# A change to a kernel

A Trainium2 kernel in raw Bass. Each change is traced through the code before it is run; then its result is given, and at the end why.

## The inputs

From the reference program:

~~~python
kernel_name = 'mk_adaln_ffn_d2_seqx_r4_59dd1c'
~~~

The reference program's inputs, by name, type and shape:

~~~text
x: float32 [8, 256, 512]
itok_Bx257_0_4111: int32 [8, 257]
itok_B_37_3939: int32 [8]
itok_B_0_6: int32 [8]
L0_cond_Wq: float32 [512, 512]
L0_cond_Wk: float32 [256, 512]
L0_cond_Wv: float32 [256, 512]
L0_cond_Wo: float32 [512, 512]
L0_cond_q_norm_scale: float32 [64]
L0_cond_k_norm_scale: float32 [64]
L0_cond_k_blocks: float32 [4112, 4, 16, 64]
L0_cond_v_blocks: float32 [4112, 4, 16, 64]
L0_ffn_gate_w: float32 [8, 512]
L0_ffn_W: float32 [512, 512]
L0_ffn_atoms: float32 [64, 4096]
L0_ffn_expert_atom_weights: float32 [8, 64]
L0_ffn_importance: float32 [8, 4096]
L0_ffn_mask_idx: int32 [4096]
L1_cond_W: float32 [512, 512]
L1_cond_A: float32 [8, 16, 512]
L1_cond_Bm: float32 [8, 512, 16]
L1_cond_scalings: float32 [8]
L1_ffn_gate_w: float32 [512, 8]
L1_ffn_fc1_w: float32 [8, 512, 512]
L1_ffn_fc1_b: float32 [8, 512]
L1_ffn_fc2_w: float32 [8, 512, 512]
L1_ffn_fc2_b: float32 [8, 512]
L1_ffn_alpha: float32 [8]
~~~

## The kernel

This version passes the check below. Parts that the changes do not touch are left out, as marked.

~~~python
import itertools
import numpy as np
import concourse.bass as bass
from concourse import mybir
from contextlib import ExitStack
F32 = mybir.dt.float32
BF16 = mybir.dt.bfloat16
I32 = mybir.dt.int32
ALU = mybir.AluOpType
ACT = mybir.ActivationFunctionType
AX = mybir.AxisListType.X
P = 128
NB, T, D = 8, 256, 512
N = NB * T
NT = N // P
KC = D // P
NH, NG, HD = 8, 4, 64
# ... lines 18 to 21 left out
NJ = 2 * WIN
# ... lines 23 to 30 left out
NS = 4096
ST = NS // P
NTILE = (2 * N + NE * (P - 1)) // P
PAIRS = (NTILE + 1) // 2
# ... lines 35 to 42 left out
DX = D + 4
# ... lines 44 to 58 left out
def program(nc, d):
    ctx = ExitStack()
    with ctx:
        def sb(name, shape, dt=F32):
            return ctx.enter_context(nc.sbuf_tensor(name, shape, dt))
# ... lines 64 to 73 left out
        tabq_a = words(R1, 4096, [NT, HD])
        tabq_b = words(R1, 5120, [NT, HD])
        rq_a = words(R1, 6144, [D])
        rq_b = words(R1, 6656, [D])
        sq_q = [words(R2, 5120 + D // 2 * s, [D // 2], BF16) for s in range(2)]
        xq = words(R1, 7168, [KC, 2 * P])
# ... lines 80 to 110 left out
        k_t = [words(R2, 1024 * s, [2, NJ]) for s in range(2)]
        q_in = words(R2, 2048, [2, D])
        q_t = [words(R2, 3072 + 1024 * s, [4, T]) for s in range(2)]
# ... lines 114 to 124 left out
        a_rows = words(R3, 0, [NT, DX])
# ... lines 126 to 164 left out
        first = sb("first", [P, NB])
# ... lines 166 to 168 left out
        part = sb("part", [P, 4])
# ... lines 170 to 186 left out
        ms_i = sb("ms_i", [P, ST], I32)
        ms_f = sb("ms_f", [P, ST])
        cell_i = sb("cell_i", [P, ST], I32)
        cell_j = sb("cell_j", [P, ST], I32)
        cell_f = sb("cell_f", [P, ST])
        dup = sb("dup", [P, ST])
        eaw_s = sb("eaw_s", [NE, 4])
        eaw_t = sb("eaw_t", [P, NE])
        tot = sb("tot", [P, ST, NE])
# ... lines 196 to 199 left out
        nw_y = sb("nw_y", [P, 16])
        nw_t = sb("nw_t", [P, 16])
        q_scale = sb("q_scale", [P, 2, 16])
# ... lines 203 to 209 stand in the diff
        t1 = sb("t1", [P, 2, NE])
        t2 = sb("t2", [P, 2, NE])
        chosen_e = sb("chosen_e", [P, 2, 2, NE])
# ... lines 213 to 238 left out
        ex_r = edge[:].rearrange("p a b c -> p (a b c)")[:, 0:2 * PAIRS]
        row_i = sb("row_i", [P, NTILE], I32)
        tile_io = sb("tile_io", [P, REST])
        rest_c = [words(R4, base, [REST, 2 * NE]) for base in (KC * DG + 2048, 4 * DX)]
        rest_m = [words(R4, base, [REST, 2 * NE]) for base in (KC * DG + 2304, 4 * DX + 256)]
        early_w = tot[:].rearrange("p t e -> p (t e)")
        base, span, e_row, e_full, e_u, e_v, e_gap = (early_w[:, NE * k:NE * (k + 1)] for k in range(7))
# ... lines 246 to 248 left out
        ps = ctx.enter_context(nc.psum_tensor("ps", [P, 8, 512], F32))
# ... lines 250 to 256 left out
            if len(dims) == 1:
                return a
            return a.rearrange("p (a b) -> p a b", b=int(dims[-1]))
# ... lines 260 to 266 stand in the diff
        for name in ("mstage kvd kvc "
                     "l_tx l_xt l_mm l_ye l_st k_in k_tx k_xt k_w k_m1 k_hg k_m2 k_ye k_yb k_st k_b2 "
                     "c_in c_x1 c_tx c_xt c_xa c_xe c_h c_x2 c_g c_st").split():
            S2[name] = sem2(name)
        S4 = {name: [sem(f"{name}_{i}") for i in range(4)] for name in ("x_in", "p1k", "l_in")}
# ... lines 272 to 281 stand in the diff
            kind = "open" if B < 0 else "first" if B == 0 else "mid" if B < NB - 1 else "last" if B < NB else "after"
            base = 0 if B < 0 else NO if B == 0 else NO + NF + NM * (min(B, NB - 1) - 1) + (NL if B == NB else 0)
            return {x: base + n for n, x in enumerate(USES[kind])}
# ... lines 285 to 294 left out
        def _(sp):
# ... lines 296 to 303 left out
            for dst, src in (
# ... lines 305 to 309 left out
                sp.dma_start(dst, src).then_inc(S["p0_dma"], 16)
            sp.dma_start(imp, d["imp_t"].rearrange("(p t) e -> p t e", t=ST)).then_inc(S["imp_d"], 16)
# ... lines 312 to 315 left out
            def load_q(b):
                sp.dma_start(xq, xt_v[:, :, 2 * b:2 * b + 2, :]).then_inc(S["xq"], 16)
            sp.wait_ge(S4["x_in"][2], 16)
            sp.dma_start(wq, d["wqkv_t"].rearrange(chunked, p=P)[:, :, 0:D]).then_inc(S["w_q"], 16)
            sp.wait_ge(S["kv_mm"], 4)
# ... lines 321 to 328 left out
            for t in range(NT):
                sp.wait_ge(S["p1o"], t + 1)
# ... lines 331 to 347 left out
            a0, x0, a1 = (d[n].rearrange("(c p a) n -> c p (a n)", c=NB, p=P) for n in ("acc0", "x", "acc1"))
            mst = d["m_buf"][0:CELLS, :].rearrange("(k p r) e -> p k (r e)", k=KC, p=P)
            def fetch_m(m):
                sp.dma_start(stage[m % 2], mst[:, KC - 1 - m // 4, 1024 * (m % 4):1024 * (m % 4 + 1)]).then_inc(S2["mstage"][m % 2], 16)
            sp.wait_ge(S["o_p1"], 1)
            load_q(1)
            sp.wait_ge(S["s_dot"], 1)
            sp.wait_ge(S["pre_w"], 1)
            for k in range(KC):
                for x in range(2):
                    row = HD * (4 * (k // 2) + 2 * x + k % 2)
                    sp.dma_start(w_o[HD * x:HD * (x + 1), k, 0:D], d["wo_t"][row:row + HD, :]).then_inc(S["att_w"], 16)
            sp.dma_start(w0_t, d["w0_t"].rearrange(chunked, p=P)).then_inc(S["att_w"], 16)
            sp.wait_ge(S["s_pv"], 1)
# ... lines 362 to 372 stand in the diff
                for c in (b, b + 1) if b == 6 else (b,) if b < 6 else ():
                    sp.dma_start(a0[c], x0[c]).then_inc(S["acc_z"], 16)
                    sp.dma_start(a1[c], zero[:, 0:T // P * D]).then_inc(S["acc_z"], 16)
# ... lines 376 to 391 stand in the diff
                sp.dma_start(xs_in[b], rows_d[bass.ds(row, P), :]).then_inc(load, 16)
            def rows0(i, b, slots=BOTH):
# ... lines 394 to 473 left out
        def _(po):
# ... lines 475 to 517 left out
            def key_roots(n):
                r = slice(2 * (n % 2), 2 * (n % 2) + 2)
                flat = "p a b -> p (a b)"
                po.wait_ge(S["kv_sq"], 2 * n + 2)
                wait(po, S["kv_nr"], 2 * n - 2)
                inverse_roots(ss[:, r].rearrange(flat), rstd[:, r].rearrange(flat), 2 * NG).then_inc(S["rst"], 2)
# ... lines 524 to 529 left out
            def new_rows(b):
                po.wait_ge(S["idx_n"], 1 if b < 2 else 2 if b < 5 else 3)
                for c in (2, 3):
                    col = c * NB + b
                    po.indirect_dma_start(out=kv[b % 2][:, c, :], out_offset=None, in_=d["new_kv"],
                                          in_offset=bass.IndirectOffsetOnAxis(ap=new_idx[:, col:col + 1], axis=0)
                                          ).then_inc(S2["kvd"][b % 2], 16)
            def scales(b):
                po.wait_ge(S["q_ss"], 2 * b + 2)
                step(inverse_roots(ssq[:], nw_y[:], 16))
                po.tensor_scalar(q_scale[:, b % 2, :], nw_y[:], -SCALE, None, ALU.mult).then_inc(S["q_nw"], 1)
            def over_rows(b):
                po.wait_ge(S2["kvc"][b % 2], 32 * (b // 2 + 1))
                for c in range(2):
                    col = c * NB + b
                    po.indirect_dma_start(out=kv[b % 2][:, c, :], out_offset=None, in_=d["new_kv"],
                                          in_offset=bass.IndirectOffsetOnAxis(ap=new_idx[:, col:col + 1], axis=0),
                                          bounds_check=N - 1, oob_is_err=False).then_inc(S2["kvd"][b % 2], 16)
# ... lines 548 to 551 left out
            def cells(t):
                if t:
                    po.wait_ge(S["mscat"], 16 * t)
                po.indirect_dma_start(out=d["m_buf"],
                                      out_offset=bass.IndirectOffsetOnAxis(ap=cell_i[:, t:t + 1], axis=0),
                                      in_=tot[:, t, :], in_offset=None, compute_op=ALU.add
                                      ).then_inc(S["mscat"], 16)
# ... lines 559 to 570 left out
            over_rows(1)
            scales(1)
# ... lines 573 to 603 stand in the diff
                for t in (2 * b, 2 * b + 1):
                    if t == NT - 1:
                        po.wait_ge(S["e_row"], 2)
                    for c in range(2):
                        send(a_rows, t, c, S["xs_sc"])
            def accumulate(sums, rows, made, stored):
                for t in range(NTILE):
# ... lines 611 to 613 left out
                    elif t > 1:
# ... lines 615 to 636 left out
        def _(pe):
# ... lines 638 to 641 left out
            def turn4(out, src):
                for k in range(KC):
                    m = pe.transpose(out[:, k * P:(k + 1) * P], src[:, k * P:(k + 1) * P], ident[:])
                return m
            def idle(n, b, lo=0):
                blocks = 4 - lo // P
                for _ in range(n):
# ... lines 649 to 653 left out
            for t in range(NT):
                if t % 4 == 0:
                    pe.wait_ge(S4["x_in"][t // 4], 16)
                wait(pe, S["kv_nr"], t - 7)
                chunks(ps[:, t % 8, :], lambda k: xt[t // 4 % 3][:, k, t % 4 * P:(t % 4 + 1) * P], lambda k: wkv[:, k, :]).then_inc(S["kv_mm"], 1)
            bk, bc = S["bk"], S["bc"]
            def turn_k4(out, s, p):
                for c in range(NC):
                    m = pe.transpose(out[:, c * P:(c + 1) * P], kv[s][:, c, p * P:(p + 1) * P], ident[:])
                return m
            def queries(t, b):
                pe.wait_ge(S["xq"], 16 * (t // 2) + 16)
                return chunks(ps[:, b, :], lambda k: xq[:, k, t % 2 * P:(t % 2 + 1) * P], lambda k: wq[:, k, :])
# ... lines 667 to 686 stand in the diff
                wait(pe, S["s_sc"], 16 * B + u + 1)
                wait(pe, S["s_pe"], 16 * B + u - 1)
                for c in range(3):
                    m = pe.transpose(ps[:, 6 + u % 2, c * P:(c + 1) * P], prob[u % 4][:, c * P:(c + 1) * P], ident[:])
                m.then_inc(S["s_pt"], 1)
            def mix(B, m, s):
                qt = m // 2
                wait(pe, S["s_pe"], 16 * B + 4 * m + 4)
                if m % 2 == 0:
                    wait(pe, S["s_ot"], 2 * B + qt)
                for c in range(3):
                    for x in range(2):
                        g = NG + 2 * (m % 2) + x
                        n = pe.matmul(ps[HD * x:HD * (x + 1), 1, KC // 2 * P * (m % 2):KC // 2 * P * (m % 2 + 1)].rearrange("p (i q) -> p i q", q=P),
                                      kv[s][:, qt + c, g * HD:(g + 1) * HD], prob_t[m % 2][:, x::2, c, :], start=(c == 0), stop=(c == 2))
                n.then_inc(S["s_pv"], 1)
# ... lines 703 to 705 left out
            def project(at, x, outs):
                wait(pe, S["s_ot"], outs)
                wait(pe, bc, at[x])
                half(x, 0).then_inc(bk, 1)
            at_v = atoms.rearrange("a (p t) -> a t p", t=ST)
            def cell_deltas():
                pe.wait_ge(S["pre_c"], 1)
                pe.wait_ge(S["atoms_d"], 32)
                pe.wait_ge(S["kv_nr"], NT)
                for t in range(ST):
# ... lines 716 to 719 left out
            def cell_sums(at, x):
                pe.wait_ge(S["eqa"], ST // 4)
                pe.wait_ge(bc, at[f"ct{x}"])
                for t in range(ST // 2):
                    m = pe.matmul(ps[:, 0, t * (NE + 1):(t + 1) * (NE + 1)], eq_all[:, ST // 2 * x + t, :], wgt[:, ST // 2 * x + t, :],
                                  start=True, stop=True)
                m.then_inc(bk, 1)
            def count(at, n):
                wait(pe, S["r_sel"], n)
                wait(pe, bc, at["rt"])
# ... lines 730 to 788 stand in the diff
            project_q(opening, 0)
            pe.wait_ge(S["kv_nr"], NT - 5)
            queries(1, 2).then_inc(S["o_p1"], 1)
# ... lines 792 to 796 left out
                chunks(ps[:, 1, 64 + k * NE:64 + (k + 1) * NE], lambda o: raw_w1[:, o, k * P:(k + 1) * P],
                       lambda o: gate1[:, o, :])
# ... lines 799 to 813 stand in the diff
            half("h1", 2).then_inc(S["e_in"], 1)
            half("a1", 3).then_inc(S["e_in"], 1)
            idle(2, 7)
            count(at, NB)
            idle(15, 7)
            pe.wait_ge(S["r_ok"], 1)
            pe.wait_ge(S["m_done"], 16)
            def turn_x(x, load, landed, done, turned, i, s):
                pe.wait_ge(load, landed)
                wait(pe, done[s], i)
                turn4(ps[:, s, :], x).then_inc(turned[s], 1)
# ... lines 825 to 854 left out
            def turn_x1(i, s):
                pe.wait_ge(S2["c_x1"][s], i + 1)
                wait(pe, S2["c_xt"][s], i)
                turn4(ps[:, s, :], x1[s]).then_inc(S2["c_tx"][s], 1)
# ... lines 859 to 930 left out
        def _(ac):
# ... lines 932 to 945 left out
            def squares(t):
                ac.wait_ge(S["kv_mm"], t + 1)
                wait(ac, S["rst"], 2 * (t // 2) - 2)
                for h in range(NG):
                    c = ac.activation(sq[t % 4][:, h * HD:(h + 1) * HD], ps[:, t % 8, h * HD:(h + 1) * HD], ACT.Square, accum_out=ss[:, t % 4, h:h + 1])
                c.then_inc(S["kv_sq"], 1)
            def scaled(t):
                ac.wait_ge(S["rst"], 2 * (t // 2) + 2)
                wait(ac, S["p1r"], t - 1)
                for h in range(NG):
                    ac.activation(nrm[t % 2][:, h * HD:(h + 1) * HD], ps[:, t % 8, h * HD:(h + 1) * HD], ACT.Copy, scale=rstd[:, t % 4, h:h + 1])
                wait(ac, S4["p1k"][t % 4], 16 * (t // 4))
                ac.activation(kv_out[t % 4][:, KD:D], ps[:, t % 8, KD:D], ACT.Copy).then_inc(S["kv_nr"], 1)
# ... lines 959 to 965 left out
                    scaled(t)
            bk, bc = S["bk"], S["bc"]
# ... lines 968 to 976 stand in the diff
                    c = ac.activation(sq_q[t % 2][:, h * HD:(h + 1) * HD], ps[:, b, h * HD:(h + 1) * HD], ACT.Square,
                                      accum_out=ssq[:, t % 2 * NH + h:t % 2 * NH + h + 1])
                c.then_inc(S["q_ss"], 1)
            def squares_q(at, t):
                ac.wait_ge(bk, at[f"p{t % 2}"] + 1)
                squares_of(t, 0)
            def row_low(at, x, t):
                wait(ac, bk, at[x] + 1)
                ac.activation(a_rows[:, t, 0:D // 2], ps[:, 0, 0:D // 2], ACT.Copy).then_inc(bc, 1)
            def expo(B, u):
                wait(ac, S["s_mx"], 16 * B + u + 1)
                wait(ac, S["s_pt"], 16 * B + u - 3)
                ac.activation(prob[u % 4], msk_s[u % 4], ACT.Exp, bias=nmx[:, u:u + 1], scale=-1.0,
                              accum_out=sums[:, u:u + 1]).then_inc(S["s_exp"], 1)
            def evac(B, u):
# ... lines 992 to 1033 stand in the diff
            squares_of(1, 2)
            ac.wait_ge(S["pre_w"], 1)
            ac.activation(w_o[:, :, D:DG], ps[:, 1, 0:KC * NE].rearrange("p (a b) -> p a b", b=NE), ACT.Copy)
# ... lines 1037 to 1049 stand in the diff
            ac.wait_ge(S["e_in"], 2)
            ac.activation(a_rows[:, NT - 1, 0:D // 2], ps[:, 3, 0:D // 2], ACT.Copy).then_inc(S["e_row"], 1)
            ac.wait_ge(S["xs_sc"], 32 * NT)
            ac.wait_ge(S["m_done"], 16)
            ac.wait_ge(S["r_ok"], 1)
            fc1_v = d["fc1"].rearrange("e (k p) n -> p k e n", p=P)
            def load_fc(dst, src, m, pieces, signal):
                k, n = m // pieces, NE // pieces
                e = slice(n * (m % pieces), n * (m % pieces + 1))
                ac.dma_start(dst[:, k, e], src[:, k, e]).then_inc(signal, 16)
# ... lines 1060 to 1154 left out
        def _(ve):
# ... lines 1156 to 1187 left out
            TS(mark_w[:, 0:1], part[:, 0:1], 1.25, -1.25 * (P - 1) / 2, ALU.mult, ALU.add).then_inc(S["mark_in"], 1)
# ... lines 1189 to 1229 left out
            ve.memset(junk[0:1, 0:1], 0.0).then_inc(S["eaw_ok"], 1)
# ... lines 1231 to 1319 left out
            def rope(src, ra, rb_, a, b, heads, t):
                sv = src.rearrange("p (h x d) -> p h x d", x=2, d=hh)
                bv = rb_.rearrange("p (h x d) -> p h x d", x=2, d=hh)
                TT(ra.rearrange("p (h d) -> p h d", d=HD), src.rearrange("p (h d) -> p h d", d=HD),
                   a[:, t, :].unsqueeze(1).broadcast_to([P, heads, HD]), ALU.mult)
                for y in range(2):
                    last = TT(bv[:, :, y], sv[:, :, 1 - y], b[:, t, y * hh:(y + 1) * hh].unsqueeze(1).broadcast_to([P, heads, hh]), ALU.mult)
                return last
            def rope_k(t):
                x = t % 2
                ve.wait_ge(S["kv_nr"], t + 1)
                rope(nrm[x], rk_a, rk_b, tabk_a, tabk_b, NG, t).then_inc(S["p1r"], 1)
                ve.drain()
# ... lines 1333 to 1348 stand in the diff
                for c in range(first, last):
                    t = slice(4 * c, 4 * c + 4)
                    TT(eq_all[:, t], mask_bc.rearrange("p (s t) -> p t s", t=ST)[:, t], ms_f[:, t].unsqueeze(2).broadcast_to([P, 4, P]),
                       ALU.is_equal).then_inc(S["eqa"], 1)
            index = index_work()
            next(index)
            for n in range(NT // 2):
                for x in range(2):
                    rope_k(2 * n + x)
                if n in (0, 1, 2, 3, 4):
                    next(index)
                if n in (2, 4):
                    next(index)
                if n == 5:
                    tables(0, tabq_a, tabq_b)
                if n == 6:
                    sparse_eq(0, 4)
            def cell_weights():
# ... lines 1367 to 1373 left out
                ve.drain().then_inc(S["wgt_ok"], 1)
            def take_cells(x):
                ve.wait_ge(S["bk"], uses(0)[f"ct{x}"] + 1)
                sums_v = ps[:, 0, 0:ST // 2 * (NE + 1)].rearrange("p (t e) -> p t e", e=NE + 1)
                half = slice(ST // 2 * x, ST // 2 * (x + 1))
                CP(tot[:, half], sums_v[:, :, 0:NE])
                TS(dup[:, half], sums_v[:, :, NE], mark_w[:, 1:2], None, ALU.is_ge).then_inc(S["bc"], 1)
            def move_cells():
                CP(cell_f[:], cell_i[:])
                ve.drain()
                TS(ms_f[:], cell_f[:], -1.0, float(CELLS), ALU.mult, ALU.add)
                ve.drain()
                TS(ms_f[:], ms_f[:], part[:, 0:1], None, ALU.add)
                ve.drain()
                TT(ms_f[:], ms_f[:], dup[:], ALU.mult)
                ve.drain()
                TT(cell_f[:], cell_f[:], ms_f[:], ALU.add)
                ve.drain()
                CP(cell_i[:], cell_f[:])
                ve.drain().then_inc(S["cell_ok"], 1)
            bk, bc = S["bk"], S["bc"]
            def outside(B):
                TS(beyond, jrow[:], neg_len[:, bass.ds(B, 1)], None, ALU.is_lt)
                ve.drain()
# ... lines 1398 to 1415 stand in the diff
            def scale(B, j):
                v = 2 * j
                wait(ve, S["s_exp"], 16 * B + v + 2)
                ve.reciprocal(rsum[:, v % NH:v % NH + 2], sums[:, v:v + 2])
                ve.drain()
                for u in (v, v + 1):
                    TS(prob[u % 4], prob[u % 4], rsum[:, u % NH:u % NH + 1], None, ALU.mult).then_inc(S["s_sc"], 1)
            def row_high(at, x, t, half):
                wait(ve, bk, at[x] + 1)
                CP(a_rows[:, t, D // 2:D], ps[:, 0, 0:D // 2])
                TS(lg[:, half, :], ps[:, 0, D // 2:DG - D // 2], 50.0, -50.0, ALU.min, ALU.max).then_inc(bc, 1)
            def add_cells():
                for m in range(16):
                    k, r = KC - 1 - m // 4, P * (m % 4)
                    for q in range(2):
# ... lines 1431 to 1438 left out
                        if q == 1:
                            add.then_inc(S["m_done"], 1)
# ... lines 1441 to 1445 left out
            def choose(layer):
# ... lines 1447 to 1506 left out
            def place0(at, t):
                wait(ve, bk, at["rt"] + 1)
                ve.memset(junk[:, 3:4], 0.0)
                return place(a_rows, t, 0, ps[:, 0, 0:2 * NE], ps[:, 0, 2 * NE:4 * NE], (bc, 1))
# ... lines 1511 to 1552 left out
            def tiles(layer):
# ... lines 1554 to 1604 left out
                TS(ex_r[:, FULL:NTILE], ex_f[:, 0:REST], -1.0, float(NE), ALU.mult, ALU.add)
# ... lines 1606 to 1608 left out
                if layer:
                    TS(row_i[:, FULL:], ex_f[:, 0:REST], base[:, 0:1], -float(P * lo), ALU.add, ALU.add)
                else:
                    CP(row_i[:, FULL:], ex_f[:, 0:REST])
                ve.drain().then_inc(S["q_ok"], 1)
# ... lines 1614 to 1669 stand in the diff
                TS(rows[:, r0:r1, D], rows[:, r0:r1, D], part[:, 0:1], None, ALU.add)
                ve.memset(rows[:, r0:r1, D + 2], 0.0)
                ve.drain()
# ... lines 1673 to 1677 left out
            for s in range(4):
                ve.wait_ge(S4["p1k"][s], 16 * (NT // 4))
                ve.memset(junk[:, 6 + s:7 + s], 0.0)
            rope_q(0)
            rope_q(1)
            outside(0)
            build_mask(0)
            sparse_eq(4, 8)
# ... lines 1686 to 1692 stand in the diff
            for _ in range(3):
                next(adds, None)
            ve.wait_ge(S["e_in"], 1)
            TS(lg[:, 1, :], ps[:, 2, D // 2:DG - D // 2], 50.0, -50.0, ALU.min, ALU.max).then_inc(S["e_lg"], 1)
            for _ in choose(0):
                pass
            for _ in place0(at, NT - 2):
                pass
            ends()
            for _ in tiles(0):
                pass
            for _ in adds:
                pass
# ... lines 1706 to 1891 left out
~~~

## The check

Each version is built for the chip and then run in the instruction-level simulator with its race detector on. The run must end, and the outputs must be finite and agree with the reference within bounds. A version can fail by a data race, a semaphore race, a deadlock, NaN or inf, wrong values, a read of memory that it has not written, or a refusal by the build. The simulator fills memory that was never written with NaN and refuses most reads of bytes that still belong to an earlier tile.

## Change 1, to the kernel above

~~~diff
--- before.py
+++ after.py
@@ -203,7 +203,7 @@
         nmx = sb("nmx", [P, 16])
         sums = sb("sums", [P, 16])
         rsum = sb("rsum", [P, NH])
-        junk = sb("junk", [P, 16])
+        junk = sb("junk", [P, 32])
         junk_a = sb("junk_a", [P, 4])
         mark_w = junk_a[:, 2:4]
         lg = sb("lg", [P, 2, NE])
@@ -260,7 +260,7 @@
         S = {}
         for name in ("rope_d gain_d p0_dma table_d imp_d mask_d atoms_d w_kv w_q raw_dma consts zero_ok rope_in rope_r idx_ok idx_n eaw_in imp_s eaw_ok mark_in mark_ok "
                      "delta wgt_ok eqa cell_ok pre_w pre_c b1_p zdone r_end zrows mscat bk bc e_in e_lg e_row "
-                     "s_dot s_mx s_exp s_sc s_pt s_pe s_pv s_ot m_done att_w kv_mm kv_sq kv_nr rst step p1r p1o o_p1 o_k o_kc q_ss q_nw q_rp xq "
+                     "s_dot s_mx s_exp s_sc s_pt s_pe s_pv s_ot m_done att_w kv_mm kv_sq kv_nr rst step p1r p1o o_p1 qt_ps qt_sb kt_ps kt_sb q_ss q_nw q_rp xq "
                      "r_sel r_slot r_ok q_ok l_f l_ex l_mt k_mt r_l r_lexp acc_z xs_sc x2_e x2_sc r_early w5 w1_ok b1_d fc1_d fc2_d c_rt c_rtc").split():
             S[name] = sem(name)
         S2 = {}
@@ -272,10 +272,10 @@
         def wait(eng, semaphore, value):
             if not isinstance(value, int) or value > 0:
                 eng.wait_ge(semaphore, value)
-        USES = {"open": ("p0", "q0"),
-                "first": ("q1", "p0", "ct0", "p1", "ct1", "q0", "k0", "k1"),
-                "mid": ("a0", "q1", "h0", "p0", "a1", "p1", "h1", "q0", "k0", "k1", "rt"),
-                "last": ("a0", "q1", "h0", "a1", "h1", "rt", "a2"),
+        USES = {"open": ("p0",),
+                "first": ("p0", "ct0", "p1", "ct1"),
+                "mid": ("a0", "h0", "p0", "a1", "p1", "h1", "rt"),
+                "last": ("a0", "h0", "a1", "h1", "rt", "a2"),
                 "after": ("h2", "rt")}
         NO, NF, NM, NL = (len(USES[k]) for k in ("open", "first", "mid", "last"))
         def uses(B):
@@ -362,11 +362,17 @@
             for n in range(2, 8):
                 zero_cells(n)
             sp.dma_start(d["m_buf"][CELLS:CELLS + P, :], zero[:, 0:NE]).then_inc(S["zdone"], 16)
+            fetch_before = {4: (0, 1), 5: (2, 3), 6: (5, 6), 7: (8, 9, 10, 11)}
+            fetch_after = {5: (4,), 6: (7,), 7: (12, 13, 14, 15)}
             for b in range(NB):
+                if b == 4:
+                    sp.wait_ge(S["mscat"], 16 * ST)
+                    for m in fetch_before[b]:
+                        fetch_m(m)
                 if b + 2 < NB:
                     sp.wait_ge(S["bk"], uses(b)["p1"] + 1)
                     load_q(b + 2)
-                for m in range(4 * b - 18, 4 * b - 16) if b in (5, 6) else (10, 11) if b == 7 else ():
+                for m in fetch_before[b] if b > 4 else ():
                     sp.wait_ge(S["m_done"], m - 1)
                     fetch_m(m)
                 sp.wait_ge(S["s_pv"], 4 * b + 2)
@@ -376,16 +382,9 @@
                 if b in (1, 2):
                     e = 4 * (b - 1)
                     sp.dma_start(xs_end[:, e:e + 4, :], zero[:, 0:DX].unsqueeze(1).broadcast_to([P, 4, DX])).then_inc(S["zdone"], 16)
-                if b == 4:
-                    sp.wait_ge(S["mscat"], 16 * ST)
-                    for m in range(2):
-                        fetch_m(m)
-                for m in range(4 * b - 16, 4 * b - 14) if b in (5, 6) else (12, 13) if b == 7 else ():
+                for m in fetch_after[b] if b > 4 else ():
                     sp.wait_ge(S["m_done"], m - 1)
                     fetch_m(m)
-            for m in (14, 15):
-                sp.wait_ge(S["m_done"], m - 1)
-                fetch_m(m)
             def rows_of(t, slots=BOTH):
                 return [sp.value_load(row_i[0:1, bass.ds(t + s, 1)], min_val=0, max_val=ROWS - P) for s in slots]
             def fetch(row, b, load):
@@ -573,31 +572,28 @@
             po.wait_ge(S["cell_ok"], 1)
             po.wait_ge(S["zdone"], 16 * 9)
             for b in range(1, NB):
-                t = 8 * (b - 1)
-                add = b <= 4
-                if add:
-                    cells(t)
+                spread = iter(range(10 * (b - 1), min(10 * b, ST)))
+                def next_cells():
+                    for t in itertools.islice(spread, 1):
+                        cells(t)
+                next_cells()
+                next_cells()
                 if b + 1 < NB:
                     po.wait_ge(S["s_pv"], 4 * b)
                     old_rows(b + 1)
+                    next_cells()
                     new_rows(b + 1)
-                    if add:
-                        cells(t + 1)
+                    next_cells()
                     over_rows(b + 1)
-                elif add:
-                    cells(t + 1)
-                if add:
-                    for n in range(2, 5):
-                        cells(t + n)
-                if b + 1 < NB:
+                    next_cells()
                     scales(b + 1)
+                next_cells()
                 for n in range(4):
                     if b >= 2:
                         if n == 0:
                             po.wait_ge(S["r_slot"], b - 1)
                         send(a_rows, 2 * b - 4 + n // 2, n % 2, S["xs_sc"])
-                    if add and n < 3:
-                        cells(t + 5 + n)
+                    next_cells()
             po.wait_ge(S["zdone"], 16 * 11)
             for b in (NB - 2, NB - 1):
                 po.wait_ge(S["r_slot"], b + 1)
@@ -667,20 +663,17 @@
             def project_q(at, t):
                 wait(pe, bc, at[f"p{t % 2}"])
                 queries(t, 0).then_inc(bk, 1)
-            def turn_q(at, t):
-                qt = t % 2
+            def turn_q(t, b):
                 pe.wait_ge(S["q_rp"], t + 1)
-                wait(pe, bc, at[f"q{qt}"])
-                turn4(ps[:, 0, :], q_in[:, qt, :]).then_inc(bk, 1)
-            def turn_k(at, p, s):
-                wait(pe, bc, at[f"k{p}"])
-                turn_k4(ps[:, 0, :], s, p).then_inc(bk, 1)
-            def dots(B, j, s):
-                wait(pe, S["s_mx"], 16 * B + 2 * j - 2)
-                for u in (2 * j, 2 * j + 1):
+                turn4(ps[:, b, :], q_in[:, t % 2, :]).then_inc(S["qt_ps"], 1)
+            def turn_k(p, s, b):
+                turn_k4(ps[:, b, :], s, p).then_inc(S["kt_ps"], 1)
+            def dots(B, g, s):
+                for u in range(4 * g, 4 * g + 4):
+                    wait(pe, S["s_mx"], 16 * B + u - 3)
                     qt, h = u // NH, HEADS[u % NH]
-                    g = h // 2
-                    base, p, jj = 64 * (g % 2), g // 2, (g // 2) * 2 + h % 2
+                    g2 = h // 2
+                    base, p, jj = 64 * (g2 % 2), g2 // 2, g2 // 2 * 2 + h % 2
                     pe.matmul(ps[:, 2 + u % 4, 0:KW], q_t[s][base:base + 64, jj, qt * P:(qt + 1) * P],
                               k_t[s][base:base + 64, p, qt * P:qt * P + KW], start=True, stop=True).then_inc(S["s_dot"], 1)
             def turn_p(B, u):
@@ -730,59 +723,68 @@
                 sel = selb16[:].rearrange("p t e -> p (t e)")
                 pe.matmul(ps[:, 0, 0:2 * NE], tri[:], sel, start=True, stop=True)
                 pe.matmul(ps[:, 0, 2 * NE:4 * NE], ones[:], sel, start=True, stop=True).then_inc(bk, 1)
+            def turn_pair(B, j):
+                turn_p(B, 2 * j)
+                turn_p(B, 2 * j + 1)
             def period(B, s, mid, first, last):
                 at = uses(B)
-                for j in range(NH):
-                    if j == 0 and first:
-                        pe.wait_ge(bc, uses(-1)["q0"] + 1)
-                        pe.wait_ge(S["wgt_ok"], 1)
-                        pe.wait_ge(S["o_kc"], 2)
-                        pe.wait_ge(S["q_rp"], 2)
-                    elif j == 0:
-                        pe.wait_ge(bc, uses(B - 1)["k1"] + 1)
-                        if B == 1:
-                            pe.wait_ge(S["att_w"], 16 * (2 * KC + 1))
-                    if j == NH // 2:
-                        pe.wait_ge(bc, at["q1"] + 1)
-                    dots(B, j, s)
-                    if j == 0 and not first:
-                        project(at, "a0", 2 * B - 1)
-                    if j == 1:
-                        turn_q(at, 2 * B + 1)
-                    if j == 2 and not last:
-                        project_q(at, 2 * B + 2)
-                    if j == 4 and not last:
-                        project_q(at, 2 * B + 3)
-                    if j == 4 and last:
-                        project(at, "h1", 2 * B)
-                    if j == 6 and not last:
-                        turn_q(at, 2 * B + 2)
-                    if j == 7 and not last:
-                        turn_k(at, 1, 1 - s)
-                    if j == 7 and last:
-                        count(at, B)
-                    for u in (2 * j - 2, 2 * j - 1):
-                        if u >= 0 or not first:
-                            turn_p(B if u >= 0 else B - 1, u % 16)
-                    if j == 1 and not first:
-                        mix(B - 1, 3, 1 - s)
-                    if j in (3, 5, 7):
-                        mix(B, (j - 3) // 2, s)
-                    if j == 1 and not first:
-                        project(at, "h0", 2 * B - 1)
-                    if j == 3 and not first:
-                        project(at, "a1", 2 * B)
-                    if j == 5 and mid:
-                        project(at, "h1", 2 * B)
-                    if j in (3, 5) and first:
-                        cell_sums(at, (j - 3) // 2)
-                    if j == 6 and not last:
-                        pe.wait_ge(S2["kvd"][1 - s], 64 * ((B + 1) // 2 + 1))
-                        turn_k(at, 0, 1 - s)
-                    if j == 7 and mid:
-                        count(at, B)
-                    if j == 7 and last:
-                        project(at, "a2", 2 * B + 1)
+                pe.wait_ge(S["qt_sb"], 2 * B + 1)
+                if first:
+                    pe.wait_ge(S["wgt_ok"], 1)
+                    pe.wait_ge(S["q_rp"], 2)
+                pe.wait_ge(S["kt_sb"], 2 * B + 2)
+                if B == 1:
+                    pe.wait_ge(S["att_w"], 16 * (2 * KC + 1))
+                dots(B, 0, s)
+                if not first:
+                    turn_pair(B - 1, 6)
+                    project(at, "a0", 2 * B - 1)
+                    turn_pair(B - 1, 7)
+                pe.wait_ge(S["s_mx"], 16 * B + 1)
+                turn_q(2 * B + 1, 2)
+                if not first:
+                    project(at, "h0", 2 * B - 1)
+                pe.wait_ge(S["qt_sb"], 2 * B + 2)
+                dots(B, 1, s)
+                if not last:
+                    project_q(at, 2 * B + 2)
+                if not first:
+                    mix(B - 1, 3, 1 - s)
+                turn_pair(B, 0)
+                dots(B, 2, s)
+                turn_pair(B, 1)
+                if first:
+                    cell_sums(at, 0)
+                else:
+                    project(at, "a1", 2 * B)
+                turn_pair(B, 2)
+                if not last:
+                    project_q(at, 2 * B + 3)
+                dots(B, 3, s)
+                turn_pair(B, 3)
+                mix(B, 0, s)
+                turn_pair(B, 4)
+                if first:
+                    cell_sums(at, 1)
+                else:
+                    project(at, "h1", 2 * B)
+                turn_pair(B, 5)
+                mix(B, 1, s)
+                if not last:
+                    pe.wait_ge(S["s_mx"], 16 * B + 15)
+                    turn_q(2 * B + 2, 4)
+                    pe.wait_ge(S2["kvd"][1 - s], 64 * ((B + 1) // 2 + 1))
+                    turn_k(0, 1 - s, 2)
+                mix(B, 2, s)
+                if not first:
+                    count(at, B)
+                if not last:
+                    pe.wait_ge(S["s_mx"], 16 * B + 16)
+                    turn_k(1, 1 - s, 5)
+                if last:
+                    turn_pair(B, 6)
+                    project(at, "a2", 2 * B + 1)
+                    turn_pair(B, 7)
             opening = uses(-1)
             pe.wait_ge(S["w_q"], 16)
             pe.wait_ge(S["kv_nr"], NT - 7)
@@ -799,15 +801,14 @@
             chunks(ps[:, 1, 128:128 + NE], lambda o: raw_b[:, o, :], lambda o: gate1[:, o, :])
             pe.wait_ge(S["eaw_ok"], 1)
             pe.transpose(ps[:, 1, 192:192 + NE], eaw, ident[0:NE, 0:NE]).then_inc(S["pre_w"], 1)
-            turn_q(opening, 0)
+            pe.wait_ge(bc, 1)
+            turn_q(0, 0)
             cell_deltas()
             pe.wait_ge(S2["kvd"][0], 64)
             for p in range(2):
-                turn_k4(ps[:, 3 + p, :], 0, p).then_inc(S["o_k"], 1)
+                turn_k(p, 0, 3 + p)
             periods(pe, period)
             at = uses(NB)
-            for u in (14, 15):
-                turn_p(NB - 1, u)
             project(at, "h2", 2 * NB - 1)
             mix(NB - 1, 3, 1)
             pe.wait_ge(S["s_ot"], 2 * NB)
@@ -968,9 +969,6 @@
             def copy_bank(b, dst):
                 return ac.activation(dst, ps[:, b, :] if len(dst.shape) == 2 else ps[:, b, :].rearrange("p (a b) -> p a b", b=P),
                                      ACT.Copy)
-            def out_of(use, dst):
-                wait(ac, bk, use + 1)
-                copy_bank(0, dst).then_inc(bc, 1)
             def squares_of(t, b):
                 wait(ac, S["q_nw"], t // 2)
                 for h in range(NH):
@@ -992,42 +990,66 @@
                 wait(ac, S["s_pt"], 16 * B + u + 1)
                 wait(ac, S["s_pv"], 4 * B + u // 4 - 1)
                 ac.activation(prob_t[u // 4 % 2][:, u % 4].rearrange(flat), ps[:, 6 + u % 2, 0:KW], ACT.Copy).then_inc(S["s_pe"], 1)
-            def q_out(at, qt, s):
-                out_of(at[f"q{qt}"], q_t[s][:, :, qt * P:(qt + 1) * P])
-            def k_out(at, p, s):
-                out_of(at[f"k{p}"], k_t[s][:, p, :])
+            def q_out(t, b, s):
+                qt = t % 2
+                ac.wait_ge(S["qt_ps"], t + 1)
+                copy_bank(b, q_t[s][:, :, qt * P:(qt + 1) * P]).then_inc(S["qt_sb"], 1)
+            def k_out(B, p, b, s):
+                ac.wait_ge(S["kt_ps"], 2 * B + p + 1)
+                copy_bank(b, k_t[s][:, p, :]).then_inc(S["kt_sb"], 1)
             def o_out(B, qt, read):
                 wait(ac, bk, read)
                 wait(ac, S["s_pv"], 4 * B + 2 * qt + 2)
                 copy_bank(1, o_t[qt].rearrange(flat)).then_inc(S["s_ot"], 1)
+            def evac_pair(B, j):
+                evac(B, 2 * j)
+                evac(B, 2 * j + 1)
             def period(B, s, mid, first, last):
                 at = uses(B)
-                for j in range(NH):
-                    if j == 1:
-                        q_out(at, 1, s)
-                    if j == 2 and not first:
-                        o_out(B - 1, 1, uses(B - 1)["h1"] + 1 if B > 1 else 0)
-                    if j == 4 and not first:
-                        row_low(at, "a1", 2 * B - 1)
-                    if j == 6:
-                        o_out(B, 0, at["h0"] + 1 if not first else 0)
-                    if j == 6 and not last:
-                        q_out(at, 0, 1 - s)
-                    if j == 7 and not last:
-                        k_out(at, 1, 1 - s)
-                    for u in (2 * j, 2 * j + 1):
-                        expo(B, u)
-                    if j == 0 and not first:
-                        row_low(at, "a0", 2 * B - 2)
-                    if j == 2 and not last:
-                        squares_q(at, 2 * B + 2)
-                    if j == 4 and not last:
-                        squares_q(at, 2 * B + 3)
-                    if j == 6 and not last:
-                        k_out(at, 0, 1 - s)
-                    for u in (2 * j - 2, 2 * j - 1):
-                        if u >= 0 or not first:
-                            evac(B if u >= 0 else B - 1, u % 16)
+                if not first:
+                    evac_pair(B - 1, 6)
+                    row_low(at, "a0", 2 * B - 2)
+                expo(B, 0)
+                q_out(2 * B + 1, 2, s)
+                expo(B, 1)
+                expo(B, 2)
+                if not first:
+                    evac_pair(B - 1, 7)
+                expo(B, 3)
+                if not last:
+                    squares_q(at, 2 * B + 2)
+                evac_pair(B, 0)
+                if not first:
+                    o_out(B - 1, 1, uses(B - 1)["h1"] + 1 if B > 1 else 0)
+                expo(B, 4)
+                expo(B, 5)
+                evac_pair(B, 1)
+                expo(B, 6)
+                if not first:
+                    row_low(at, "a1", 2 * B - 1)
+                expo(B, 7)
+                expo(B, 8)
+                evac_pair(B, 2)
+                expo(B, 9)
+                if not last:
+                    squares_q(at, 2 * B + 3)
+                evac_pair(B, 3)
+                expo(B, 10)
+                expo(B, 11)
+                evac_pair(B, 4)
+                expo(B, 12)
+                evac_pair(B, 5)
+                o_out(B, 0, at["h0"] + 1 if not first else 0)
+                expo(B, 13)
+                if not last:
+                    q_out(2 * B + 2, 4, 1 - s)
+                    k_out(B + 1, 0, 2, 1 - s)
+                    k_out(B + 1, 1, 5, 1 - s)
+                expo(B, 14)
+                expo(B, 15)
+                if last:
+                    evac_pair(B, 6)
+                    evac_pair(B, 7)
             opening = uses(-1)
             squares_q(opening, 0)
             ac.wait_ge(S["o_p1"], 1)
@@ -1037,13 +1059,10 @@
             ac.activation(w1_g[:].rearrange("p a b -> p (a b)"), ps[:, 1, 64:64 + KC * NE], ACT.Copy)
             ac.activation(eaw_t[:], ps[:, 1, 192:192 + NE], ACT.Copy)
             ac.activation(lora_b[:, D:DG], ps[:, 1, 128:128 + NE], ACT.Copy).then_inc(S["pre_c"], 1)
-            q_out(opening, 0, 0)
+            q_out(0, 0, 0)
             for p in range(2):
-                ac.wait_ge(S["o_k"], p + 1)
-                copy_bank(3 + p, k_t[0][:, p, :]).then_inc(S["o_kc"], 1)
+                k_out(0, p, 3 + p, 0)
             periods(ac, period)
-            evac(NB - 1, 14)
-            evac(NB - 1, 15)
             o_out(NB - 1, 1, uses(NB - 1)["h1"] + 1)
             ac.wait_ge(S["e_lg"], 1)
             ac.activation(a_rows[:, NT - 1, D // 2:D], ps[:, 2, 0:D // 2], ACT.Copy).then_inc(S["e_row"], 1)
@@ -1333,16 +1352,18 @@
                 wait(ve, S4["p1k"][t % 4], 16 * (t // 4))
                 TT(kv_out[t % 4][:, 0:KD], rk_a, rk_b, ALU.add).then_inc(S["p1o"], 1)
                 ve.drain()
-            def rope_q(t):
-                ve.wait_ge(S["q_ss"], t + 1)
-                last = rope(ps[:, 2 if t == 1 else 0, :], rq_a, rq_b, tabq_a, tabq_b, NH, t)
-                if t != 1:
-                    last.then_inc(S["bc"], 1)
-                ve.drain()
-                if t > 1:
-                    ve.wait_ge(S["bk"], uses(t // 2 - 1 - (1 - t % 2))[f"q{t % 2}"] + 1)
-                TT(q_in[:, t % 2, :], rq_a, rq_b, ALU.add).then_inc(S["q_rp"], 1)
-                ve.drain()
+            def rope_q(t, part=(0, 1)):
+                if 0 in part:
+                    ve.wait_ge(S["q_ss"], t + 1)
+                    last = rope(ps[:, 2 if t == 1 else 0, :], rq_a, rq_b, tabq_a, tabq_b, NH, t)
+                    if t != 1:
+                        last.then_inc(S["bc"], 1)
+                if 1 in part:
+                    ve.drain()
+                    if t > 1:
+                        ve.wait_ge(S["qt_ps"], t - 1)
+                    TT(q_in[:, t % 2, :], rq_a, rq_b, ALU.add).then_inc(S["q_rp"], 1)
+                    ve.drain()
             def sparse_eq(first, last):
                 if first == 0:
                     ve.wait_ge(S["mask_d"], 16)
@@ -1398,18 +1419,19 @@
                 ve.scalar_tensor_tensor(beyond, jrow[:], room[:, bass.ds(B, 1)], beyond, ALU.is_ge, ALU.max)
                 ve.drain()
             def build_mask(qt):
+                ve.drain()
                 ve.scalar_tensor_tensor(mask[:, qt, :], beyond[:, qt * P:qt * P + KW], -BIG, band[:], ALU.mult, ALU.min)
                 ve.drain()
-            def tops(B, j):
-                if j == 0:
-                    ve.wait_ge(S["q_nw"], B + 1)
-                    ve.memset(junk_a[:, 0:1], 0.0)
-                wait(ve, S["s_dot"], 16 * B + 2 * j + 2)
-                ve.memset(junk[:, j:j + 1], 0.0)
-                if 16 * B + 2 * j - 2 > 0:
-                    wait(ve, S["s_exp"], 16 * B + 2 * j - 2)
-                    ve.memset(junk[:, 8 + j:9 + j], 0.0)
-                for u in (2 * j, 2 * j + 1):
+            def tops(B, *heads):
+                for u in heads:
+                    if u == 0:
+                        ve.wait_ge(S["q_nw"], B + 1)
+                        ve.memset(junk_a[:, 0:1], 0.0)
+                    wait(ve, S["s_dot"], 16 * B + u + 1)
+                    ve.memset(junk[:, u:u + 1], 0.0)
+                    if 16 * B + u - 3 > 0:
+                        wait(ve, S["s_exp"], 16 * B + u - 3)
+                        ve.memset(junk[:, 16 + u:17 + u], 0.0)
                     ve.tensor_tensor_reduce(out=msk_s[u % 4], in0=ps[:, 2 + u % 4, 0:KW], in1=mask[:, u // NH, :],
                                             scale=q_scale[:, B % 2, u:u + 1], scalar=3e38, op0=ALU.add, op1=ALU.min,
                                             accum_out=nmx[:, u:u + 1]).then_inc(S["s_mx"], 1)
@@ -1614,56 +1636,74 @@
                 CP(run[:], region0[:])
                 yield
             adds = add_cells()
+            def between(B, n):
+                if B == 0 and n < 4 or B in (1, 2) and n in (1, 3):
+                    next(index)
+                if B == 4 and n > 2 or B in (5, 6):
+                    next(adds, None)
+                if B == 7:
+                    next(adds, None)
+                    next(adds, None)
             def period(B, s, mid, first, last):
                 at = uses(B)
-                for j in range(NH):
-                    if j or not first:
-                        scale(B if j else B - 1, (j - 1) % NH)
-                    if j == 2 and not first:
-                        row_high(at, "h0", 2 * B - 2, 0)
-                    if j == 5 and last:
-                        row_high(at, "h1", 2 * B - 1, 1)
-                    if j == 6 and mid:
-                        row_high(at, "h1", 2 * B - 1, 1)
-                    if j == 4 and first:
-                        take_cells(0)
-                    if j == 6 and first:
-                        take_cells(1)
-                        move_cells()
-                    tops(B, j)
-                    if j == 0:
-                        build_mask(1)
-                    if j == 2 and not last:
-                        outside(B + 1)
-                    if j == 4 and not last:
-                        build_mask(0)
-                    if j == 3 and not last:
-                        rope_q(2 * B + 2)
-                    if j == 5 and not last:
-                        rope_q(2 * B + 3)
-                    if first and j in (1, 4, 6, 7) or B in (1, 2) and j in (1, 4):
-                        next(index)
-                    if j == 6 and B in (1, 2):
-                        mark(a_rows, 0 if B == 1 else 4, 4 if B == 1 else NT)
-                    if j == 6 and B == 2:
-                        ve.memset(ex_r, 0.0)
-                    if j == (5 if last else 6) and not first:
-                        chosen = choose(0)
-                        next(chosen)
-                    if j == (6 if last else 7) and not first:
-                        next(chosen)
-                    if j == 7 and not first:
-                        for _ in place0(at, 2 * B - 2):
-                            pass
-                    if j == 7 and last:
-                        wait(ve, bk, at["a2"] + 1)
-                        CP(a_rows[:, 2 * B, 0:D // 2], ps[:, 0, 0:D // 2]).then_inc(bc, 1)
-                    if B == 5 and j >= 2 or B > 5:
-                        next(adds, None)
-                    if B in (5, 6) and j in (1, 4) and (B == 6 or j == 4):
-                        next(adds, None)
-                    if B == 7 and j == 1:
-                        next(adds, None)
+                between(B, 0)
+                tops(B, 0)
+                build_mask(1)
+                tops(B, 1)
+                between(B, 1)
+                tops(B, 2, 3)
+                if not first:
+                    row_high(at, "h0", 2 * B - 2, 0)
+                tops(B, 4)
+                if not last:
+                    outside(B + 1)
+                scale(B, 0)
+                tops(B, 5)
+                scale(B, 1)
+                tops(B, 6, 7)
+                between(B, 2)
+                if not last:
+                    rope_q(2 * B + 2, (0,))
+                    build_mask(0)
+                tops(B, 8)
+                scale(B, 2)
+                if not last:
+                    rope_q(2 * B + 2, (1,))
+                tops(B, 9)
+                between(B, 3)
+                if first:
+                    take_cells(0)
+                tops(B, 10, 11)
+                scale(B, 3)
+                scale(B, 4)
+                tops(B, 12, 13)
+                between(B, 4)
+                if not last:
+                    rope_q(2 * B + 3, (0,))
+                tops(B, 14, 15)
+                scale(B, 5)
+                if not last:
+                    rope_q(2 * B + 3, (1,))
+                if first:
+                    take_cells(1)
+                    move_cells()
+                else:
+                    row_high(at, "h1", 2 * B - 1, 1)
+                if B in (1, 2):
+                    mark(a_rows, 0 if B == 1 else 4, 4 if B == 1 else NT)
+                if B == 2:
+                    ve.memset(ex_r, 0.0)
+                if not first:
+                    for _ in choose(0):
+                        pass
+                scale(B, 6)
+                if not first:
+                    for _ in place0(at, 2 * B - 2):
+                        pass
+                scale(B, 7)
+                if last:
+                    wait(ve, bk, at["a2"] + 1)
+                    CP(a_rows[:, 2 * B, 0:D // 2], ps[:, 0, 0:D // 2]).then_inc(bc, 1)
             def mark(rows, r0, r1):
                 TS(rows[:, r0:r1, D], iof[:, r0:r1], float(P), 1.0, ALU.mult, ALU.add)
                 ve.drain()
@@ -1686,7 +1726,6 @@
             cell_weights()
             periods(ve, period)
             at = uses(NB)
-            scale(NB - 1, NH - 1)
             for _ in range(2):
                 next(adds, None)
             row_high(at, "h2", NT - 2, 0)
~~~

### Trace

1. The diff, in order.
 - `junk` grows from 16 to 32 columns.
 - `o_k`/`o_kc` become `qt_ps qt_sb kt_ps kt_sb`.
 - `USES` loses its q and k entries and is reordered.
 - SP gets new `fetch_before`/`fetch_after` tables for `stage[m % 2]`.
 - Pool spreads `cells(t)` ten to an iteration.
 - PE: `turn_q`, `turn_k` and `dots` take banks 0 or 2..5, with a new `period` order.
 - ACT: `q_out`, `k_out` and a new order.
 - DVE: `rope_q` in two parts, `tops` per head, a new `between`, a new order.

2. Names and space. `junk` adds 64 bytes per partition. `tops` touches `junk[:, u]` and `junk[:, 16 + u]`, at most column 31, so it fits. The parameter `part` of `rope_q` hides the tensor `part`, but that body never uses the tensor. Closed.

3. Bank 0 tickets.
 - First: PE issues p0, ct0, p1, ct1.
 - Mid: a0, h0, p0, a1, p1, h1, rt.
 - Last: a0, h0, a1, h1, rt, a2.
 - All three match `USES`. In the opening, `rope_q(0)` brings `bc` to 1 and PE has `pe.wait_ge(bc, 1)` before `turn_q(0, 0)`. `q_out(0, 0, 0)` raises `qt_sb` to 1, awaited at the start of period 0 before bank 0 is reused. Closed.

4. Banks 2..5. Can a transpose overwrite live scores?
 - `turn_q(2B+1, 2)` waits `s_mx` 16B+1, so head 0 has left bank 2. Head 4 returns there after `qt_sb` 2B+2.
 - At the end, `turn_q(2B+2, 4)` waits 16B+15, covering head 14 in bank 4. `turn_k(0, .., 2)` follows head 12. `turn_k(1, .., 5)` waits 16B+16, covering head 15.
 - The next period waits `qt_sb` 2(B+1)+1 and `kt_sb` 2(B+1)+2.
 - The evacuations are therefore ordered before new writes. The Trainium skill on PSUM asks for a guard per bank and quadrant, and these semaphores give it.

5. SBUF slots.
 - `expo(B,u)` waits `s_pt` 16B+u-3 before writing `prob[u % 4]`.
 - `tops` waits `s_exp` 16B+u-3 before `msk_s[u % 4]`.
 - `rope_q(t)` part 1 drains, then waits `qt_ps` t-1, the transpose of t-2 from the same `q_in` half.
 - `build_mask(1)` precedes `outside(B + 1)`, and `build_mask(0)` follows head 7. Closed.

6. Period 0 progress.
 - `tops` 0..3 need no earlier exponential. PE heads 4..7 wait `s_mx` 1..4.
 - `project_q(at, 2)` leads to `squares_q` and then `rope_q(2, (0,))`, which frees bank 0. `cell_sums(at, 0)` feeds `take_cells(0)`, then p1, then `rope_q(3, (0,))`, then ct1.
 - Heads 12..15 wait at most `s_mx` 12, which `tops(10, 11)` gives. `tops` 15 needs `expo` 11, which needs `s_pt` 8 from `turn_pair(B, 3)` and `scale` 3.
 - Period 0 completes.

7. A mid period.
 - `row_high` h0 needs PE a0, `row_low`, then h0, all ahead of head 4. `mix(B, 2)` needs `s_pe` 16B+12 and `s_ot` 2B+1, both from ACT before its `k_out`.
 - `count` needs `choose`, which DVE reaches without `expo` 14. `scale(B, 6)` needs `expo` 13, issued before `q_out`.
 - No cycle among PE, ACT and DVE apart from the adds.

8. Pool. With b+1 < NB there are 2+1+1+1+1+4 = 10 calls of `next_cells`: b=1 covers 0..9, b=2 10..19, b=3 20..29, b=4 30 and 31. All 32 are sent. SP at b=4 waits `mscat` 512 before `load_q(6)`. Pool reaches cell 31 at the top of its b=4 iteration, needing nothing from that load. Closed.

9. The fetches of `stage`. The sequence is 0,1 | 2,3 | 4 | 5,6 | 7 | 8..11 | 12..15, and each m from 2 waits `m_done` m-1, so fetch m follows add m-2.
 - When is m=2 fetched? At SP b=5, the code first executes `sp.wait_ge(S["bk"], uses(b)["p1"] + 1)` and `load_q(7)`, and only then `for m in fetch_before[b] if b > 4 else ()`.
 - m=2 therefore arrives only after PE has issued p1 of period 5.

10. When does DVE want m=2?
 - `add_cells` has 16 values of m and two of q. Its yield and `mstage` wait are left out. The former schedule took 7+10+9 steps in the periods and 5 after, 31 in all, which fits one step per (m, q).
 - With that reading, `between(4,3)` and `between(4,4)` do m=0; `between(5,0)` and `between(5,1)` do m=1; `between(5,2)` starts m=2, q=0.
 - A read of `stage[0]` for m=2 must wait for its second load.

11. Can p1 of period 5 be issued while DVE stands in `between(5,2)`?
 - PE's `project_q(at, 13)` waits `bc` at `at["p1"]`, meaning a0, h0, p0 and a1 are all consumed.
 - p0's consumer is `rope_q(2 * B + 2, (0,))`, printed on DVE just after `between(B, 2)`. Already `project(at, "a1", 2 * B)` is held for that `bc`.
 - The ring: DVE waits for fetch 2, SP for `bk` of p1, PE for `bc` of p0, and that increment sits behind DVE's own wait.

12. Did the old order have this ring? Its adds in period 5 began at j=2: m=0 and m=1 through j=4, m=2 at j=5. `rope_q(2B+2)` ran at j=3, before any use of m=2, and PE issued p1 at j=4. The move creates the ring.

13. Periods 6 and 7. SP has no `load_q` there. m=3's second half precedes fetch 5, and m=4 was fetched after `s_pv` 22. The later adds follow their loads, so only period 5 closes a ring.

14. Weighing. Bank reuse, tickets and slots close on printed waits. The ring in period 5 is independent of timing if the hidden generator takes one (m, q) per step; a finer yield would avoid it. The forecast is a hang in period 5, with DVE held on the m=2 stage load.

Verdict before the run: it deadlocks (chance of passing: 27 in 100).

### Result

The version deadlocked.

~~~text
DeadlockException: Deadlock detected!
simulate(): machine quiescent with 38 timeline(s) still parked — deadlock:
  core 0 I-10065: parked on SemWait { wait: SyncWait { sync_type: semaphore, id: 185, ant_name: Some("mstage_0"), wait_mode: sem_ge_imm, wait_value: Some(32), wait_reg: None }, receive_overhead_ns: 7 }
  core 0 I-166: parked on SemWait { wait: SyncWait { sync_type: semaphore, id: 132, ant_name: Some("bk"), wait_mode: sem_ge_imm, wait_value: Some(38), wait_reg: None }, receive_overhead_ns: 0 }
  core 0 I-1911: parked on SemWait { wait: SyncWait { sync_type: semaphore, id: 159, ant_name: Some("q_ss"), wait_mode: sem_ge_imm, wait_value: Some(14), wait_reg: None }, receive_overhead_ns: 35 }
[cut]
~~~

## Trying a fix

Steps 9 to 11 found this ring: DVE's likely wait is `mstage_0` at 32 (m=2), SP holds at `bk` 38 (p1 of period 5), and Pool's `q_ss` 14 follows. SP must fetch m=2 and 3, which need only earlier adds, before that wait.

~~~diff
--- before.py
+++ after.py
@@ -370,10 +370,10 @@
                     for m in fetch_before[b]:
                         fetch_m(m)
+                for m in fetch_before[b] if b > 4 else ():
+                    sp.wait_ge(S["m_done"], m - 1)
+                    fetch_m(m)
                 if b + 2 < NB:
                     sp.wait_ge(S["bk"], uses(b)["p1"] + 1)
                     load_q(b + 2)
-                for m in fetch_before[b] if b > 4 else ():
-                    sp.wait_ge(S["m_done"], m - 1)
-                    fetch_m(m)
                 sp.wait_ge(S["s_pv"], 4 * b + 2)
                 for c in (b, b + 1) if b == 6 else (b,) if b < 6 else ():
~~~

Fetches 2 and 3 wait for `m_done` 1 and 2, which DVE likely reaches by `between(5, 1)`, before either q projection of period 5 is consumed. `load_q(7)` then follows p1 and is needed only in period 6. Fetch 4 waits for `m_done` 3, likely from `between(5, 3)`, so it precedes period 6. The remaining risk is a second fault in periods 5 to 7 or the tail, in lines left out, which the hang hid. Chance of passing: 80 in 100.

The patched version passed the check.

The pass confirms that the ring in period 5 was the only fault the check could see; the patched version was not run on a chip. It cures the fault and gives up nothing visible: `load_q(7)` now also waits for the adds behind `m_done` 1 and 2, but by the trace's reading of the left-out `add_cells` those come before p1 anyway. Periods 6 and 7, without a `load_q`, keep their order. The try says that SP must fetch m=2 and 3 before that wait, but only fetch 2 had to move: by the same reading DVE first uses m=3 in `between(5, 4)`, after head 12, which PE issues after p1.

## Why change 1 failed

The rule comes from the code: SP issues in program order, so a fetch placed behind a wait needs that wait met first. SP had the wait for p1 ahead of fetch 2 before the change too; what protected it was DVE, which consumed p0 before its first use of the fetch for m=2. A chip would hang as well: the Trainium skill on debugging hangs lists unsatisfiable semaphore waits as a cause (not run).

The trace in hindsight. The forecast was right, by the right cause. Step 11 decided it, on the fetch order of step 9. Step 1 is false where it says `USES` "is reordered": the q and k entries go and the survivors keep their order, for example a0, h0, p0, a1, p1, h1, rt in "mid". Step 10 rested on left-out lines, inferring one step per (m, q) from the old count 7+10+9+5 = 31; the message settles that doubt as far as it matters. The patched version, which changes only the order of SP's loads, supports step 13's claim that periods 6 and 7 close no ring.

To carry over. When consumer work moves on one engine, check the queue that issues its loads: every wait printed ahead of the load must be reachable without work that the consumer does only after using that load.
